# Deformable convolution, layer norm and top-2 expert feed-forward over image row groups

A Trainium2 kernel in raw Bass, and a series of changes to it. Each change is traced through the code, then its result is given.

The kernel walks groups of 512 tokens (eight image rows) through five stages, A, P, B, M and O, which lag the iteration by 0, 1, 9, 10 and 11. Stage A normalises channels and SP stores `xn` into the DRAM table `patch_table`; stage P computes offsets, corner weights and table indices into the 16-slot rings `idx_ring` and `w_ring`. In stage B the Pool queue gathers 36 samples per group into six `patch` slots, ScalarE and VectorE blend four corners into `samp`, and TensorE transposes and convolves them in PSUM. Stages M and O finish the second normalisation, begun in B, and run the top-2 router, eight experts and the output transpose. Every engine walks the same `segments`, and hand-written counting semaphores order producers and consumers.

## The inputs

The reference program's inputs, by name, type and shape:

~~~text
x: float32 [4, 256, 64, 64]
L0_conv_weight: float32 [256, 256, 3, 3]
L0_conv_bias: float32 [256]
L0_conv_p_weight: float32 [27, 256, 3, 3]
L0_conv_p_bias: float32 [27]
L0_ffn_router_w: float32 [8, 256]
L0_ffn_w1: float32 [8, 256, 256]
L0_ffn_b1: float32 [8, 256]
L0_ffn_w2: float32 [8, 256, 256]
L0_ffn_b2: float32 [8, 256]
~~~

## The kernel

This version passes the check below.

~~~python
from contextlib import ExitStack
import concourse.bass as bass
from concourse import mybir
F32 = mybir.dt.float32
I32 = mybir.dt.int32
ALU = mybir.AluOpType
ACT = mybir.ActivationFunctionType
AX = mybir.AxisListType.X
PT = 128
C = 256
CC = C // PT
HW = 64
TILES = 4
GT = TILES * PT
ROWS = GT // HW
GPI = HW // ROWS
TAPS = 9
OFF = 3 * TAPS
TW = HW + 2
TH = HW + 1
ENT = 2 * C
SAMP = TILES * TAPS
PAIRS = SAMP // 2
GRING = 6
SRING = 6
TRING = 3
E = 8
LN_C_EPS, LN_T_EPS = 1e-6, 1e-5
RING = 16
LAG_P, LAG_B, LAG_M, LAG_O = 1, 9, 10, 11
def build(nc, groups, xg, conv_w, conv_b, off_w, off_b, router_w, w1, b1, w2, b2,
          ident_c, stack_c, tapy_c, tapx_c, rowbase_c, idxbase_c, rev_c, out):
    images = groups // GPI
    table = nc.dram_tensor("patch_table", (images * TH * TW, ENT), F32, kind="Internal").ap()
    ctx = ExitStack()
    with ctx:
        def sb(name, shape, dt=F32):
            return ctx.enter_context(nc.sbuf_tensor(name, shape, dt))
        def bank(name, shape):
            return ctx.enter_context(nc.psum_tensor(name, shape, F32))
        def sem(name):
            return ctx.enter_context(nc.semaphore(name))
        convw = sb("convw", [PT, TAPS, CC, C])
        convb = sb("convb", [PT, C])
        offw = sb("offw", [PT, CC, 3, 3, 32])
        offb = sb("offb", [PT, TILES, OFF])
        rw = sb("rw", [PT, CC, E])
        w1s = sb("w1s", [PT, E, CC, C])
        w2s = sb("w2s", [PT, E, CC, C])
        b1s = sb("b1s", [PT, E, CC])
        b2s = sb("b2s", [E, C])
        ident = sb("ident", [PT, PT])
        stack = sb("stack", [96, OFF])
        tapy = sb("tapy", [PT, SAMP])
        tapx = sb("tapx", [PT, SAMP])
        rowbase = sb("rowbase", [PT, groups])
        idxbase = sb("idxbase", [PT, groups])
        rev = sb("rev", [PT, TILES, E])
        minus_half = sb("minus_half", [PT, TILES])
        zeros = sb("zeros", [PT, ENT])
        xa = sb("xa", [PT, CC, GT])
        xn = sb("xn", [PT, TILES, C])
        chan = sb("chan", [PT, CC, HW + 2, HW])
        st_a = sb("st_a", [PT, TILES, 6])
        mv_a = sb("mv_a", [PT, TILES, 2])
        ve_a = sb("ve_a", [PT, TILES])
        rs_a = sb("rs_a", [PT, TILES])
        shifted = sb("shifted", [96, ROWS, HW])
        po = sb("po", [PT, TILES, OFF])
        pos = sb("pos", [PT, 2, SAMP])
        cell_i = sb("cell_i", [PT, 2, SAMP], I32)
        cell = sb("cell", [PT, 2, SAMP])
        over = sb("over", [PT, 2, SAMP])
        hi_w = sb("hi_w", [PT, 2, SAMP])
        lo_w = sb("lo_w", [PT, 2, SAMP])
        mask = sb("mask", [PT, SAMP])
        my = sb("my", [PT, 2, SAMP])
        flat = sb("flat", [PT, SAMP])
        idx_ring = sb("idx_ring", [PT, RING, SAMP], I32)
        w_ring = sb("w_ring", [PT, RING, 4, SAMP])
        idx = sb("idx", [PT, SAMP], I32)
        w_act = sb("w_act", [PT, SAMP])
        w_dve = sb("w_dve", [PT, 3, SAMP])
        patch = sb("patch", [PT, GRING, 4 * C])
        samp = sb("samp", [PT, SRING, C])
        sampT = sb("sampT", [PT, TRING, 2, CC, PT])
        xb = sb("xb", [PT, CC, GT])
        x1 = sb("x1", [PT, TILES, C])
        z = sb("z", [PT, TILES, C])
        st_b = sb("st_b", [PT, 6])
        mv_b = sb("mv_b", [PT, 2])
        ve_b = sb("ve_b", [PT, 1])
        rs_b = sb("rs_b", [PT, 1])
        zT = sb("zT", [PT, CC, GT])
        lg = sb("lg", [PT, TILES, E])
        lg2 = sb("lg2", [PT, TILES, E])
        cand = sb("cand", [PT, TILES, E])
        hot1 = sb("hot1", [PT, TILES, E])
        hot2 = sb("hot2", [PT, TILES, E])
        ex = sb("ex", [PT, TILES, E])
        red = sb("red", [PT, 6, TILES])
        comb = sb("comb", [PT, TILES, E])
        combT = sb("combT", [E, TILES, PT])
        hT = sb("hT", [PT, 2, CC, GT])
        acc = sb("acc", [PT, TILES, C])
        outT = sb("outT", [PT, CC, GT])
        ps_t = [bank(f"ps_t{i}", [PT, 2, CC, PT]) for i in range(2)]
        ps_conv = [bank(f"ps_conv{i}", [PT, GT]) for i in range(2)]
        ps_m = bank("ps_m", [PT, GT])
        ps_h = bank("ps_h", [PT, GT])
        ps_y = [bank(f"ps_y{i}", [PT, GT]) for i in range(2)]
        s_ident = sem("s_ident")
        s_const = sem("s_const")
        s_zero = sem("s_zero")
        s_offw0 = sem("s_offw0")
        s_pad = sem("s_pad")
        s_xa = sem("s_xa")
        s_xb = sem("s_xb")
        s_tab = sem("s_tab")
        s_out = sem("s_out")
        s_patch = [sem(f"s_patch{i}") for i in range(GRING)]
        s_idx = sem("s_idx")
        s_a_tok = sem("s_a_tok")
        s_a_raw = sem("s_a_raw")
        s_a_norm = sem("s_a_norm")
        s_a_back = sem("s_a_back")
        s_a_rows = sem("s_a_rows")
        s_p_conv = sem("s_p_conv")
        s_p_shift = sem("s_p_shift")
        s_p_off = sem("s_p_off")
        s_p_po = sem("s_p_po")
        s_p_tanh = sem("s_p_tanh")
        s_p_done = sem("s_p_done")
        s_wact = sem("s_wact")
        s_first = sem("s_first")
        s_samp = sem("s_samp")
        s_trans = sem("s_trans")
        s_sampT = sem("s_sampT")
        s_conv = sem("s_conv")
        s_x1 = sem("s_x1")
        s_z = sem("s_z")
        s_xb_used = sem("s_xb_used")
        s_zt_t = sem("s_zt_t")
        s_zt = sem("s_zt")
        s_logit = sem("s_logit")
        s_lg = sem("s_lg")
        s_ex = sem("s_ex")
        s_comb = sem("s_comb")
        s_ct_t = sem("s_ct_t")
        s_ct = sem("s_ct")
        s_h = sem("s_h")
        s_g = sem("s_g")
        s_y = sem("s_y")
        s_acc = sem("s_acc")
        s_o_t = sem("s_o_t")
        s_o = sem("s_o")
        s_var_a = sem("s_var_a")
        s_rstd_a = sem("s_rstd_a")
        s_var = sem("s_var")
        s_rstd = sem("s_rstd")
        s_ve = sem("s_ve")
        s_ve_a = sem("s_ve_a")
        s_wdve = sem("s_wdve")
        s_acc0 = sem("s_acc0")
        s_seen_dve = sem("s_seen_dve")
        s_seen_pool = sem("s_seen_pool")
        s_st_a = sem("s_st_a")
        s_place = sem("s_place")
        s_blend = sem("s_blend")
        s_fin = sem("s_fin")
        s_top = sem("s_top")
        YUSES = TILES * (E + 1)
        YM = TILES * E
        CONSTS = [(convw, conv_w), (convb, conv_b.partition_broadcast(PT)), (rw, router_w), (w1s, w1), (w2s, w2),
                  (b1s, b1), (b2s, b2), (stack, stack_c), (tapy, tapy_c), (tapx, tapx_c),
                  (rowbase, rowbase_c), (idxbase, idxbase_c), (rev, rev_c)]
        N_CONST = len(CONSTS) + CC * 3 + TILES
        N_PAD = 4 + images - 1
        last = groups + LAG_O
        cuts = sorted({0, 1, 2, GPI, LAG_B, LAG_B + 1, LAG_B + 2, LAG_B + 3, groups, groups + 1, groups + LAG_B,
                       groups + LAG_B + 1, last})
        segments = [(a, b) for a, b in zip(cuts, cuts[1:])]
        def active(i):
            return {s: 0 <= i - lag < groups
                    for s, lag in (("A", 0), ("P", LAG_P), ("B", LAG_B), ("M", LAG_M), ("O", LAG_O))}
        def iterate(eng, body):
            for lo, hi in segments:
                if hi - lo == 1:
                    body(lo, active(lo))
                else:
                    with eng.Fori(lo, hi) as i:
                        body(i, active(lo))
        def wait(eng, semaphore, value):
            if not isinstance(value, int) or value > 0:
                eng.wait_ge(semaphore, value)
        def tile_of(s):
            return s // TAPS, s % TAPS
        ends_at = {(TAPS * t + TAPS - 1) // 2: t for t in range(TILES)}
        block = ctx.enter_context(nc.Block())
        @block.sync
        def _(sp):
            sp.dma_start(ident[:], ident_c).then_inc(s_ident, 16)
            for dst, src in CONSTS:
                sp.dma_start(dst[:], src).then_inc(s_const, 16)
            sp.wait_ge(s_offw0, 1)
            for cc in range(CC):
                for ky in range(3):
                    sp.dma_start(offw[:, cc, ky, :, 0:OFF], off_w[:, cc, ky]).then_inc(s_const, 16)
            for t in range(TILES):
                sp.dma_start(offb[:, t], off_b.partition_broadcast(PT)).then_inc(s_const, 16)
            sp.wait_ge(s_zero, 1)
            first = table[0:TH * TW].rearrange("(y x) e -> y x e", x=TW)
            sp.dma_start(first[0, 1:HW + 1, 0:C], zeros[0:HW, 0:C]).then_inc(s_pad, 16)
            sp.dma_start(first[HW, 1:HW + 1, C:ENT], zeros[0:HW, 0:C]).then_inc(s_pad, 16)
            sp.dma_start(first[:, 0, :], zeros[0:TH, :]).then_inc(s_pad, 16)
            sp.dma_start(first[:, TW - 1, :], zeros[0:TH, :]).then_inc(s_pad, 16)
            for b in range(1, images):
                rest = table[b * TH * TW:(b + 1) * TH * TW].rearrange("(x y) e -> x y e", x=TW)
                sp.dma_start(rest, zeros[0:TW].unsqueeze(1).broadcast_to([TW, TH, ENT])).then_inc(s_pad, 16)
            def body(i, on):
                a = i
                if isinstance(i, int) and i == GPI:
                    sp.wait_ge(s_pad, 16 * N_PAD)
                if on["A"]:
                    wait(sp, s_a_tok, 2 * a)
                    sp.dma_start(xa[:], xg[a]).then_inc(s_xa, 16)
                    wait(sp, s_a_norm, a + 1)
                    entries = table.rearrange("(y x) e -> y x e", x=TW)
                    for half in range(2):
                        for r in range(2):
                            y = a * ROWS + a // GPI + (r + 1 - half)
                            dst = entries[bass.ds(y, TILES, 2), 1:HW + 1, half * C:(half + 1) * C]
                            sp.dma_start(dst.rearrange("t x c -> x t c"),
                                         xn[HW * r:HW * r + HW]).then_inc(s_tab, 16)
                if on["O"]:
                    o = i - LAG_O
                    wait(sp, s_o, CC * o + CC)
                    sp.dma_start(out[o], outT[:]).then_inc(s_out, 16)
            iterate(sp, body)
            sp.wait_ge(s_out, 16 * groups)
            sp.wait_ge(s_tab, 64 * groups)
            sp.wait_ge(s_pad, 16 * N_PAD)
        @block.gpsimd
        def _(pool):
            nc.gpsimd.memset(zeros[:], 0.0).then_inc(s_zero, 1)
            nc.gpsimd.memset(minus_half[:], -0.5)
            nc.gpsimd.memset(offw[:], 0.0).then_inc(s_offw0, 1)
            nc.gpsimd.memset(shifted[:], 0.0)
            nc.gpsimd.memset(chan[:, :, 0:1], 0.0)
            nc.gpsimd.memset(chan[:, :, HW + 1:HW + 2], 0.0).then_inc(s_zero, 1)
            def body(i, on):
                a, g, m = i, i - LAG_B, i - LAG_M
                def rsqrt_tile(t, gg):
                    wait(pool, s_var, TILES * gg + t + 1)
                    wait(pool, s_z, TILES * gg + t)
                    pool.sem_inc(s_seen_pool, 1)
                    nc.gpsimd.tensor_scalar(ve_b[:], mv_b[:, 1:2], LN_T_EPS, None, ALU.add).then_inc(s_ve, 1)
                    wait(pool, s_ve, TILES * gg + t + 1)
                    nc.gpsimd.tensor_tensor(rs_b[:], ve_b[:], minus_half[:, 0:1], ALU.pow).then_inc(s_rstd, 1)
                def rsqrt_channels():
                    wait(pool, s_var_a, a + 1)
                    wait(pool, s_a_norm, a)
                    pool.sem_inc(s_seen_pool, 1)
                    nc.gpsimd.tensor_scalar(ve_a[:], mv_a[:, :, 1], LN_C_EPS, None, ALU.add).then_inc(s_ve_a, 1)
                    wait(pool, s_ve_a, a + 1)
                    nc.gpsimd.tensor_tensor(rs_a[:], ve_a[:], minus_half[:], ALU.pow).then_inc(s_rstd_a, 1)
                if not on["B"]:
                    if on["M"]:
                        rsqrt_tile(TILES - 1, m)
                    if on["A"]:
                        rsqrt_channels()
                    return
                wait(pool, s_p_done, g + 1)
                for slot in range(GRING):
                    wait(pool, s_patch[slot], 16 * (SAMP // GRING) * g)
                nc.gpsimd.tensor_copy(idx[:], idx_ring[:, g % RING]).then_inc(s_idx, 1)
                wait(pool, s_idx, g + 1)
                wait(pool, s_tab, 64 * GPI * (g // GPI) + 64 * GPI)
                wait(pool, s_xb_used, g)
                pool.dma_start(xb[:], xg[g]).then_inc(s_xb, 16)
                for s in range(SAMP):
                    pool.wait_ge(s_pad, 16 * N_PAD)
                    wait(pool, s_samp, SAMP * g + s - GRING + 1)
                    pool.sem_inc(s_seen_pool, 1)
                    nc.gpsimd.indirect_dma_start(
                        patch[:, s % GRING], None, table,
                        bass.IndirectOffsetOnAxis(idx[:, s:s + 1], 0)).then_inc(s_patch[s % GRING], 16)
                    if s == 7 and on["M"]:
                        rsqrt_tile(TILES - 1, m)
                    if s == 13 and on["A"]:
                        rsqrt_channels()
                    if s in (19, 27, 35):
                        rsqrt_tile((19, 27, 35).index(s), g)
            iterate(pool, body)
        @block.scalar
        def _(act):
            act.wait_ge(s_zero, 2)
            def body(i, on):
                a, p, g, m, o = i, i - LAG_P, i - LAG_B, i - LAG_M, i - LAG_O
                if isinstance(i, int) and i == LAG_P:
                    act.wait_ge(s_const, 16 * N_CONST)
                def first_corner(j):
                    for s in (2 * j, 2 * j + 1):
                        wait(act, s_patch[s % GRING], 16 * (SAMP // GRING) * g + 16 * (s // GRING) + 16)
                        wait(act, s_trans, PAIRS * g + j - SRING // 2 + 1)
                        nc.scalar.activation(samp[:, s % SRING], patch[:, s % GRING, 0:C], ACT.Copy,
                                             scale=w_act[:, s:s + 1]).then_inc(s_first, 1)
                def keep_pair(j):
                    wait(act, s_trans, PAIRS * g + j + 1)
                    wait(act, s_conv, PAIRS * g + j - TRING + 1)
                    nc.scalar.copy(sampT[:, j % TRING], ps_t[j % 2][:]).then_inc(s_sampT, 1)
                def gelu(e, fc):
                    wait(act, s_h, CC * E * m + CC * e + fc + 1)
                    wait(act, s_y, YUSES * m + TILES * e if e >= 2 else YUSES * (m - 1) + TILES * (E + e))
                    nc.scalar.activation(hT[:, e % 2, fc], ps_h[:], ACT.Gelu,
                                         bias=b1s[:, e, fc:fc + 1]).then_inc(s_g, 1)
                if on["B"]:
                    wait(act, s_p_done, g + 1)
                    wait(act, s_first, SAMP * g)
                    nc.scalar.copy(w_act[:], w_ring[:, g % RING, 0]).then_inc(s_wact, 1)
                    wait(act, s_wact, g + 1)
                    first_corner(0)
                for j in range(PAIRS):
                    first_half = j >= 3 and j % 2 == 1 and on["M"]
                    if on["B"] and j + 1 < PAIRS:
                        first_corner(j + 1)
                    if first_half:
                        gelu((j - 3) // 2, 0)
                    if on["B"]:
                        keep_pair(j)
                    if first_half:
                        gelu((j - 3) // 2, 1)
                    if j in (0, 2) and on["A"]:
                        q = j // 2
                        wait(act, s_a_tok, 2 * a + q + 1)
                        wait(act, s_tab, 64 * a)
                        wait(act, s_a_back, 2 * a)
                        nc.scalar.copy(xn[:, 2 * q:2 * q + 2].rearrange("p t c -> p (t c)"),
                                       ps_m[:]).then_inc(s_a_raw, 1)
                    if j == 1 and on["M"]:
                        for cc in range(CC):
                            wait(act, s_zt_t, CC * m + cc + 1)
                            wait(act, s_h, CC * E * m)
                            nc.scalar.copy(zT[:, cc], (ps_h, ps_m)[cc][:]).then_inc(s_zt, 1)
                    if j in (3, 4) and on["O"]:
                        cc = j - 3
                        wait(act, s_out, 16 * o)
                        wait(act, s_o_t, CC * o + cc + 1)
                        nc.scalar.copy(outT[:, cc], ps_m[:]).then_inc(s_o, 1)
                    if j == 3 and on["M"]:
                        wait(act, s_lg, m + 1)
                        nc.scalar.activation(ex[:], ex[:], ACT.Exp).then_inc(s_ex, 1)
                    if j in (5, 6) and on["A"]:
                        q = j - 5
                        wait(act, s_a_back, 2 * a + q + 1)
                        wait(act, s_p_conv, a - 1)
                        row = (a % GPI) * ROWS + 1 + 4 * q
                        dst = chan[:, :, bass.ds(row, 4), :].rearrange("p c r w -> p c (r w)")
                        nc.scalar.copy(dst, ps_m[:].rearrange("p (c n) -> p c n", c=CC)).then_inc(s_a_rows, 1)
                    if j == 8 and on["P"]:
                        wait(act, s_p_conv, p + 1)
                        wait(act, s_p_off, p)
                        ps = ps_m[:].rearrange("p (r w) -> p r w", w=HW)
                        nc.scalar.copy(shifted[0:32, :, 1:HW], ps[0:32, :, 0:HW - 1])
                        nc.scalar.copy(shifted[32:64, :, :], ps[32:64, :, :])
                        nc.scalar.copy(shifted[64:96, :, 0:HW - 1], ps[64:96, :, 1:HW]).then_inc(s_p_shift, 1)
                    if j == 11 and on["P"]:
                        wait(act, s_p_po, p + 1)
                        wait(act, s_p_done, p)
                        nc.scalar.activation(mask[:].rearrange("p (t k) -> p t k", t=TILES), po[:, :, 2 * TAPS:OFF],
                                             ACT.Tanh, scale=0.5).then_inc(s_p_tanh, 1)
            iterate(act, body)
        @block.vector
        def _(dve):
            def body(i, on):
                a, p, g, m, o = i, i - LAG_P, i - LAG_B, i - LAG_M, i - LAG_O
                if isinstance(i, int) and i == LAG_P:
                    dve.wait_ge(s_const, 16 * N_CONST)
                def chain(semaphore, per_group, group, done=0):
                    links = [done]
                    def link(ins):
                        links[0] += 1
                        assert links[0] <= per_group
                        ins.then_inc(semaphore, 1)
                        wait(dve, semaphore, per_group * group + links[0])
                    return link
                def blend(j):
                    pair = (2 * j, 2 * j + 1)
                    for c in range(1, 4):
                        for s in pair:
                            src = patch[:, s % GRING, c * C:(c + 1) * C]
                            if c == 1:
                                wait(dve, s_patch[s % GRING], 16 * (SAMP // GRING) * g + 16 * (s // GRING) + 16)
                                wait(dve, s_first, SAMP * g + s + 1)
                            else:
                                wait(dve, s_blend, 2 * SAMP * g + 4 * j + 2 * (c - 2) + (s % 2) + 1)
                            ins = nc.vector.scalar_tensor_tensor(
                                samp[:, s % SRING], src, w_dve[:, c - 1, s:s + 1], samp[:, s % SRING],
                                ALU.mult, ALU.add)
                            ins.then_inc(s_samp if c == 3 else s_blend, 1)
                def finish_tile(t, gg):
                    wait(dve, s_conv, PAIRS * gg + (TAPS * t + TAPS - 1) // 2 + 1)
                    ins = nc.vector.tensor_tensor(x1[:, t], ps_conv[t % 2][:, 0:C], convb[:], ALU.add)
                    ins.then_inc(s_x1, 1)
                    wait(dve, s_x1, TILES * gg + t + 1)
                    nc.vector.bn_stats(st_b[:], x1[:, t]).then_inc(s_fin, 1)
                    wait(dve, s_fin, TILES * gg + t + 1)
                    dve.sem_inc(s_seen_dve, 1)
                    nc.vector.bn_aggr(mv_b[:], st_b[:]).then_inc(s_var, 1)
                def norm_tile(t, gg):
                    wait(dve, s_var, TILES * gg + t + 1)
                    wait(dve, s_rstd, TILES * gg + t + 1)
                    wait(dve, s_zt_t, CC * gg)
                    nc.vector.tensor_scalar(z[:, t], x1[:, t], mv_b[:, 0:1], rs_b[:], ALU.subtract,
                                            ALU.mult).then_inc(s_z, 1)
                    wait(dve, s_z, TILES * gg + t + 1)
                def add_expert(e, mm):
                    for t in range(TILES):
                        use = TILES * (e + 1) + t
                        wait(dve, s_y, YUSES * mm + use + 1)
                        wait(dve, s_acc, YUSES * mm + use - TILES + 1)
                        nc.vector.scalar_tensor_tensor(acc[:, t], ps_y[use % 2][:, 0:C], comb[:, t, e:e + 1], acc[:, t],
                                                       ALU.mult, ALU.add).then_inc(s_acc, 1)
                def channel_stats():
                    wait(dve, s_a_raw, 2 * a + 2)
                    for t in range(TILES):
                        ins = nc.vector.bn_stats(st_a[:, t], xn[:, t])
                    ins.then_inc(s_st_a, 1)
                    wait(dve, s_st_a, a + 1)
                    dve.sem_inc(s_seen_dve, 1)
                    for t in range(TILES):
                        ins = nc.vector.bn_aggr(mv_a[:, t], st_a[:, t])
                    ins.then_inc(s_var_a, 1)
                def norm_channels():
                    wait(dve, s_var_a, a + 1)
                    wait(dve, s_rstd_a, a + 1)
                    for t in range(TILES):
                        ins = nc.vector.tensor_scalar(xn[:, t], xn[:, t], mv_a[:, t, 0:1], rs_a[:, t:t + 1],
                                                      ALU.subtract, ALU.mult)
                    ins.then_inc(s_a_norm, 1)
                def top2():
                    then = chain(s_top, 20, m)
                    wait(dve, s_logit, m + 1)
                    wait(dve, s_acc, YUSES * m)
                    then(nc.vector.tensor_copy(lg[:], ps_y[0][:, 0:TILES * E].rearrange("p (t e) -> p t e", e=E)))
                    def over_experts(r):
                        return red[:, r].unsqueeze(2).broadcast_to([PT, TILES, E])
                    then(nc.vector.tensor_reduce(red[:, 0], lg[:], AX, ALU.max))
                    nc.vector.tensor_tensor(ex[:], lg[:], over_experts(0), ALU.subtract).then_inc(s_lg, 1)
                    then(nc.vector.tensor_tensor(cand[:], lg[:], over_experts(0), ALU.is_equal))
                    then(nc.vector.tensor_tensor(cand[:], cand[:], rev[:], ALU.mult))
                    then(nc.vector.tensor_reduce(red[:, 1], cand[:], AX, ALU.max))
                    then(nc.vector.tensor_tensor(hot1[:], cand[:], over_experts(1), ALU.is_equal))
                    then(nc.vector.scalar_tensor_tensor(lg2[:], hot1[:], -3.0e38, lg[:], ALU.mult, ALU.add))
                    then(nc.vector.tensor_reduce(red[:, 1], lg2[:], AX, ALU.max))
                    then(nc.vector.tensor_tensor(cand[:], lg2[:], over_experts(1), ALU.is_equal))
                    then(nc.vector.tensor_tensor(cand[:], cand[:], rev[:], ALU.mult))
                    then(nc.vector.tensor_reduce(red[:, 1], cand[:], AX, ALU.max))
                    then(nc.vector.tensor_tensor(hot2[:], cand[:], over_experts(1), ALU.is_equal))
                    then(nc.vector.tensor_tensor(hot1[:], hot1[:], hot2[:], ALU.add))
                    wait(dve, s_ex, m + 1)
                    then(nc.vector.tensor_reduce(red[:, 2], ex[:], AX, ALU.add))
                    then(nc.vector.reciprocal(red[:, 2], red[:, 2]))
                    then(nc.vector.tensor_tensor(ex[:], ex[:], over_experts(2), ALU.mult))
                    then(nc.vector.tensor_tensor(ex[:], ex[:], hot1[:], ALU.mult))
                    then(nc.vector.tensor_reduce(red[:, 3], ex[:], AX, ALU.add))
                    then(nc.vector.tensor_scalar(red[:, 3], red[:, 3], 1e-12, None, ALU.max))
                    then(nc.vector.reciprocal(red[:, 3], red[:, 3]))
                    nc.vector.tensor_tensor(comb[:], ex[:], over_experts(3), ALU.mult).then_inc(s_comb, 1)
                    wait(dve, s_comb, m + 1)
                def place_samples():
                    then = chain(s_place, 12, p)
                    wait(dve, s_p_off, p + 1)
                    wait(dve, s_p_tanh, p)
                    nc.vector.tensor_tensor(po[:], ps_m[:, 0:TILES * 32].rearrange(
                        "p (t k) -> p t k", k=32)[:, :, 0:OFF], offb[:], ALU.add).then_inc(s_p_po, 1)
                    wait(dve, s_p_po, p + 1)
                    def tk(ap):
                        return ap.rearrange("p (t k) -> p t k", t=TILES)
                    nc.vector.scalar_tensor_tensor(tk(pos[:, 0]), tk(tapy[:]), rowbase[:, bass.ds(p, 1)],
                                                   po[:, :, 0:2 * TAPS:2], ALU.add, ALU.add)
                    then(nc.vector.tensor_tensor(tk(pos[:, 1]), tk(tapx[:]), po[:, :, 1:2 * TAPS:2], ALU.add))
                    then(nc.vector.tensor_scalar(pos[:], pos[:], -1.0, float(HW), ALU.max, ALU.min))
                    then(nc.vector.tensor_copy(cell_i[:], pos[:]))
                    then(nc.vector.tensor_copy(cell[:], cell_i[:]))
                    then(nc.vector.tensor_tensor(over[:], cell[:], pos[:], ALU.is_gt))
                    then(nc.vector.tensor_tensor(cell[:], cell[:], over[:], ALU.subtract))
                    then(nc.vector.tensor_scalar(cell[:], cell[:], float(HW - 1), None, ALU.min))
                    then(nc.vector.tensor_tensor(hi_w[:], pos[:], cell[:], ALU.subtract))
                    then(nc.vector.tensor_scalar(lo_w[:], hi_w[:], -1.0, 1.0, ALU.mult, ALU.add))
                    wait(dve, s_p_tanh, p + 1)
                    then(nc.vector.tensor_scalar(mask[:], mask[:], 0.5, 0.5, ALU.mult, ALU.add))
                    nc.vector.tensor_tensor(my[:, 0], lo_w[:, 0], mask[:], ALU.mult)
                    then(nc.vector.tensor_tensor(my[:, 1], hi_w[:, 0], mask[:], ALU.mult))
                    then(nc.vector.scalar_tensor_tensor(flat[:], cell[:, 0], float(TW), cell[:, 1], ALU.mult, ALU.add))
                    for c in range(4):
                        nc.vector.tensor_tensor(w_ring[:, p % RING, c], my[:, c % 2],
                                                (lo_w if c < 2 else hi_w)[:, 1], ALU.mult)
                    nc.vector.tensor_scalar(idx_ring[:, p % RING], flat[:], idxbase[:, bass.ds(p, 1)], None,
                                            ALU.add).then_inc(s_p_done, 1)
                if on["B"]:
                    wait(dve, s_p_done, g + 1)
                    wait(dve, s_samp, SAMP * g)
                    nc.vector.tensor_copy(w_dve[:], w_ring[:, g % RING, 1:4]).then_inc(s_wdve, 1)
                    wait(dve, s_wdve, g + 1)
                for j in range(PAIRS):
                    if on["B"]:
                        blend(j)
                    if j == 0 and on["M"]:
                        finish_tile(TILES - 1, m)
                    if j == 1 and on["M"]:
                        norm_tile(TILES - 1, m)
                    if j in (1, 2) and on["O"]:
                        add_expert(E - 3 + j, o)
                    if j == 3 and on["A"]:
                        channel_stats()
                    if j == 3 and on["M"]:
                        top2()
                    if j == 4 and on["A"]:
                        norm_channels()
                    if j == 5 and on["M"]:
                        wait(dve, s_o_t, CC * m)
                        nc.vector.tensor_tensor(acc[:], x1[:], z[:], ALU.add).then_inc(s_acc0, 1)
                        wait(dve, s_ct_t, m + 1)
                        nc.vector.tensor_copy(combT[:].rearrange("p t n -> p (t n)"), ps_y[1][0:E]).then_inc(s_ct, 1)
                        wait(dve, s_acc0, m + 1)
                    if j == 6 and on["M"]:
                        for t in range(TILES):
                            wait(dve, s_y, YUSES * m + t + 1)
                            nc.vector.tensor_tensor(acc[:, t], ps_y[t % 2][:, 0:C], acc[:, t],
                                                    ALU.add).then_inc(s_acc, 1)
                    if j >= 7 and j % 2 == 1 and on["M"]:
                        add_expert((j - 7) // 2, m)
                    if on["B"] and j - 2 in ends_at:
                        finish_tile(ends_at[j - 2], g)
                    if on["B"] and (j - 4 in ends_at or j == PAIRS - 1):
                        norm_tile(ends_at.get(j - 4, 2), g)
                    if j == 11 and on["P"]:
                        place_samples()
            iterate(dve, body)
        @block.tensor
        def _(pe):
            pe.wait_ge(s_ident, 16)
            def body(i, on):
                a, p, g, m, o = i, i - LAG_P, i - LAG_B, i - LAG_M, i - LAG_O
                if isinstance(i, int) and i == LAG_P:
                    pe.wait_ge(s_const, 16 * N_CONST)
                    pe.wait_ge(s_zero, 2)
                def transpose_pair(j):
                    wait(pe, s_samp, SAMP * g + 2 * j + 2)
                    wait(pe, s_sampT, PAIRS * g + j - 1)
                    for h in range(2):
                        for cc in range(CC):
                            ins = nc.tensor.transpose(ps_t[j % 2][:, h, cc],
                                                      samp[:, (2 * j + h) % SRING, cc * PT:(cc + 1) * PT], ident[:])
                    ins.then_inc(s_trans, 1)
                def convolve_pair(j):
                    wait(pe, s_sampT, PAIRS * g + j + 1)
                    for h in range(2):
                        t, k = tile_of(2 * j + h)
                        dst = ps_conv[t % 2][:, 0:C]
                        if k == 0:
                            wait(pe, s_x1, TILES * g + t - 1)
                            if t == 0:
                                wait(pe, s_xb, 16 * g + 16)
                            for cc in range(CC):
                                ins = nc.tensor.matmul(dst[:, cc * PT:(cc + 1) * PT], xb[:, cc, t * PT:(t + 1) * PT],
                                                       ident[:], start=(cc == 0), stop=False, is_transpose=True,
                                                       skip_group_check=True)
                            if t == TILES - 1:
                                ins.then_inc(s_xb_used, 1)
                        for cc in range(CC):
                            ins = nc.tensor.matmul(dst, sampT[:, j % TRING, h, cc], convw[:, k, cc],
                                                   start=False, stop=(k == TAPS - 1 and cc == CC - 1),
                                                   skip_group_check=True)
                    ins.then_inc(s_conv, 1)
                def first_product(e, fc):
                    wait(pe, s_g, CC * E * m + CC * e + fc)
                    wait(pe, s_zt, CC * m + CC)
                    for cc in range(CC):
                        ins = nc.tensor.matmul(ps_h[:], w1s[:, e, cc, fc * PT:(fc + 1) * PT], zT[:, cc],
                                               start=(cc == 0), stop=(cc == CC - 1))
                    ins.then_inc(s_h, 1)
                def second_product(e, mm):
                    wait(pe, s_g, CC * E * mm + CC * e + CC)
                    for t in range(TILES):
                        use = TILES * (e + 1) + t
                        wait(pe, s_acc, YUSES * mm + use - 1)
                        for fc in range(CC):
                            ins = nc.tensor.matmul(ps_y[use % 2][:, 0:C], hT[:, e % 2, fc, t * PT:(t + 1) * PT],
                                                   w2s[:, e, fc], start=(fc == 0), stop=(fc == CC - 1))
                        ins.then_inc(s_y, 1)
                def misc_bank_free():
                    wait(pe, s_p_po, min(p, groups) if isinstance(i, int) else (p if on["P"] else groups))
                for j in range(PAIRS):
                    first_half = j >= 3 and j % 2 == 1 and on["M"]
                    if first_half:
                        first_product((j - 3) // 2, 0)
                    if on["B"]:
                        if j:
                            convolve_pair(j - 1)
                        transpose_pair(j)
                    if first_half:
                        first_product((j - 3) // 2, 1)
                    if j in (0, 1) and on["O"]:
                        second_product(E - 2 + j, o)
                    if j in (0, 2) and on["A"]:
                        q = j // 2
                        wait(pe, s_xa, 16 * a + 16)
                        wait(pe, s_a_rows, 2 * a)
                        misc_bank_free()
                        wait(pe, s_a_raw, 2 * a + q)
                        if q and on["M"]:
                            wait(pe, s_zt, CC * m + CC)
                        for t in (2 * q, 2 * q + 1):
                            for cc in range(CC):
                                col = (t % 2) * C + cc * PT
                                ins = nc.tensor.transpose(ps_m[:, col:col + PT],
                                                          xa[:, cc, t * PT:(t + 1) * PT], ident[:])
                        ins.then_inc(s_a_tok, 1)
                    if j == 1 and on["M"]:
                        wait(pe, s_z, TILES * m + TILES)
                        wait(pe, s_g, CC * E * m)
                        if on["A"]:
                            wait(pe, s_a_raw, 2 * a + 1)
                        misc_bank_free()
                        wait(pe, s_o, CC * (m - 1))
                        for cc in range(CC):
                            for t in range(TILES):
                                ins = nc.tensor.transpose((ps_h, ps_m)[cc][:, t * PT:(t + 1) * PT],
                                                          z[:, t, cc * PT:(cc + 1) * PT], ident[:])
                            ins.then_inc(s_zt_t, 1)
                    if j == 2 and on["M"]:
                        wait(pe, s_zt, CC * m + CC)
                        wait(pe, s_acc, YUSES * m)
                        for t in range(TILES):
                            for cc in range(CC):
                                ins = nc.tensor.matmul(ps_y[0][:, t * E:(t + 1) * E], zT[:, cc, t * PT:(t + 1) * PT],
                                                       rw[:, cc], start=(cc == 0), stop=(cc == CC - 1))
                        ins.then_inc(s_logit, 1)
                    if j in (3, 4) and on["O"]:
                        cc = j - 3
                        wait(pe, s_acc, YUSES * o + YUSES)
                        if on["A"]:
                            wait(pe, s_a_raw, 2 * a + 2)
                        if on["M"]:
                            wait(pe, s_zt, CC * m + CC)
                        misc_bank_free()
                        wait(pe, s_o, CC * o + cc)
                        for t in range(TILES):
                            ins = nc.tensor.transpose(ps_m[:, t * PT:(t + 1) * PT],
                                                      acc[:, t, cc * PT:(cc + 1) * PT], ident[:])
                        ins.then_inc(s_o_t, 1)
                    if j == 4 and on["M"]:
                        wait(pe, s_comb, m + 1)
                        for t in range(TILES):
                            ins = nc.tensor.transpose(ps_y[1][0:E, t * PT:(t + 1) * PT], comb[:, t], ident[:])
                        ins.then_inc(s_ct_t, 1)
                    if j == 5 and on["M"]:
                        wait(pe, s_ct, m + 1)
                        for t in range(TILES):
                            if t >= 2:
                                wait(pe, s_acc, YUSES * m + t - 1)
                            nc.tensor.matmul(ps_y[t % 2][:, 0:C], combT[:, t], b2s[:], start=True,
                                             stop=True).then_inc(s_y, 1)
                    if j in (5, 6) and on["A"]:
                        q = j - 5
                        wait(pe, s_a_norm, a + 1)
                        if on["O"]:
                            wait(pe, s_o, CC * o + CC)
                        wait(pe, s_a_rows, 2 * a + q)
                        for t in (2 * q, 2 * q + 1):
                            for cc in range(CC):
                                col = cc * 2 * PT + (t % 2) * PT
                                ins = nc.tensor.transpose(ps_m[:, col:col + PT],
                                                          xn[:, t, cc * PT:(cc + 1) * PT], ident[:])
                        ins.then_inc(s_a_back, 1)
                    if j >= 6 and j % 2 == 0 and on["M"]:
                        second_product((j - 6) // 2, m)
                    if j == 8 and on["P"]:
                        wait(pe, s_a_rows, 2 * a + 2 if on["A"] else 2 * groups)
                        if on["O"]:
                            wait(pe, s_o, CC * o + CC)
                        misc_bank_free()
                        for n, (ky, cc) in enumerate((ky, cc) for ky in range(3) for cc in range(CC)):
                            row = (p % GPI) * ROWS + ky
                            src = chan[:, cc, bass.ds(row, ROWS), :].rearrange("p r w -> p (r w)")
                            ins = nc.tensor.matmul(ps_m[0:96], offw[:, cc, ky].rearrange("p x o -> p (x o)"), src,
                                                   start=(n == 0), stop=(n == 5))
                        ins.then_inc(s_p_conv, 1)
                    if j == 10 and on["P"]:
                        wait(pe, s_p_shift, p + 1)
                        for t in range(TILES):
                            lhs = shifted[:, 2 * t:2 * t + 2, :].rearrange("p r w -> p (r w)")
                            ins = nc.tensor.matmul(ps_m[:, t * 32:t * 32 + OFF], lhs, stack[:],
                                                   start=True, stop=True)
                        ins.then_inc(s_p_off, 1)
                if on["B"]:
                    convolve_pair(PAIRS - 1)
            iterate(pe, body)
def run_inputs(np, x, L0_conv_weight, L0_conv_bias, L0_conv_p_weight, L0_conv_p_bias,
               L0_ffn_router_w, L0_ffn_w1, L0_ffn_b1, L0_ffn_w2, L0_ffn_b2):
    groups = x.shape[0] * GPI
    p = np.arange(PT)
    t, k = np.arange(SAMP) // TAPS, np.arange(SAMP) % TAPS
    g = np.arange(groups)
    f32 = np.float32
    every = np.ones((PT, 1), f32)
    arrays = {
        "xg": x.reshape(-1, CC, PT, GPI, GT).transpose(0, 3, 2, 1, 4).reshape(groups, PT, CC, GT),
        "conv_w": L0_conv_weight.reshape(C, CC, PT, TAPS).transpose(2, 3, 1, 0),
        "conv_b": L0_conv_bias,
        "off_w": L0_conv_p_weight.reshape(OFF, CC, PT, 3, 3).transpose(2, 1, 3, 4, 0),
        "off_b": L0_conv_p_bias.reshape(OFF),
        "router_w": L0_ffn_router_w.reshape(E, CC, PT).transpose(2, 1, 0),
        "w1": L0_ffn_w1.reshape(E, CC, PT, C).transpose(2, 0, 1, 3),
        "b1": L0_ffn_b1.reshape(E, CC, PT).transpose(2, 0, 1),
        "w2": L0_ffn_w2.reshape(E, CC, PT, C).transpose(2, 0, 1, 3),
        "b2": L0_ffn_b2,
        "ident_c": np.eye(PT, dtype=f32),
        "stack_c": np.vstack([np.eye(32, OFF, dtype=f32)] * 3),
        "tapy_c": every * (2 * t + k // 3).astype(f32),
        "tapx_c": (p[:, None] % HW + k % 3 - 1).astype(f32),
        "rowbase_c": ((g % GPI) * ROWS + p[:, None] // HW - 1).astype(f32),
        "idxbase_c": every * ((g // GPI) * (TH * TW) + TW + 1).astype(f32),
        "rev_c": np.ones((PT, TILES, 1), f32) * (E - np.arange(E)).astype(f32),
    }
    return groups, {n: np.ascontiguousarray(a) for n, a in arrays.items()}
def kernel(**inputs):
    import numpy as np
    import concourse.bacc as bacc
    from concourse.bass_utils import run_bass_kernel_spmd
    groups, arrays = run_inputs(np, **{n: np.asarray(a) for n, a in inputs.items()})
    nc = bacc.Bacc("TRN2", target_bir_lowering=False, num_devices=1)
    args = [nc.dram_tensor(n, a.shape, mybir.dt.from_np(a.dtype), kind="ExternalInput").ap()
            for n, a in arrays.items()]
    out = nc.dram_tensor("out", (groups, PT, CC, GT), F32, kind="ExternalOutput").ap()
    build(nc, groups, *args, out)
    r = run_bass_kernel_spmd(nc, [arrays], core_ids=[0]).results[0]["out"]
    return r.reshape(-1, GPI, PT, CC, GT).transpose(0, 3, 2, 1, 4).reshape(inputs["x"].shape)
~~~

## The check

Each version is built for the chip and then run in the instruction-level simulator with its race detector on. The run must end, and the outputs must be finite and agree with the reference within bounds. A version can fail by a data race (a PSUM bank conflict among them), a semaphore race, a deadlock, NaN or inf, wrong values, a read of memory that it has not written, or a refusal by the build. The simulator fills memory that was never written with NaN and refuses most reads of bytes that still belong to an earlier tile.

## Change 1, to the kernel above

~~~diff
--- before.py
+++ after.py
@@ -175,9 +175,9 @@
                   (b1s, b1), (b2s, b2), (stack, stack_c), (tapy, tapy_c), (tapx, tapx_c),
                   (rowbase, rowbase_c), (idxbase, idxbase_c), (rev, rev_c)]
         N_CONST = len(CONSTS) + CC * 3 + TILES
-        N_PAD = 4 + images - 1
+        N_PAD = 4 * images
         last = groups + LAG_O
-        cuts = sorted({0, 1, 2, GPI, LAG_B, LAG_B + 1, LAG_B + 2, LAG_B + 3, groups, groups + 1, groups + LAG_B,
+        cuts = sorted({0, 1, 2, LAG_B, LAG_B + 1, LAG_B + 2, LAG_B + 3, groups, groups + 1, groups + LAG_B,
                        groups + LAG_B + 1, last})
         segments = [(a, b) for a, b in zip(cuts, cuts[1:])]
         def active(i):
@@ -209,18 +209,14 @@
             for t in range(TILES):
                 sp.dma_start(offb[:, t], off_b.partition_broadcast(PT)).then_inc(s_const, 16)
             sp.wait_ge(s_zero, 1)
-            first = table[0:TH * TW].rearrange("(y x) e -> y x e", x=TW)
-            sp.dma_start(first[0, 1:HW + 1, 0:C], zeros[0:HW, 0:C]).then_inc(s_pad, 16)
-            sp.dma_start(first[HW, 1:HW + 1, C:ENT], zeros[0:HW, 0:C]).then_inc(s_pad, 16)
-            sp.dma_start(first[:, 0, :], zeros[0:TH, :]).then_inc(s_pad, 16)
-            sp.dma_start(first[:, TW - 1, :], zeros[0:TH, :]).then_inc(s_pad, 16)
-            for b in range(1, images):
-                rest = table[b * TH * TW:(b + 1) * TH * TW].rearrange("(x y) e -> x y e", x=TW)
-                sp.dma_start(rest, zeros[0:TW].unsqueeze(1).broadcast_to([TW, TH, ENT])).then_inc(s_pad, 16)
+            for b in range(images):
+                t4 = table[b * TH * TW:(b + 1) * TH * TW].rearrange("(y x) e -> y x e", x=TW)
+                sp.dma_start(t4[0, 1:HW + 1, 0:C], zeros[0:HW, 0:C]).then_inc(s_pad, 16)
+                sp.dma_start(t4[HW, 1:HW + 1, C:ENT], zeros[0:HW, 0:C]).then_inc(s_pad, 16)
+                sp.dma_start(t4[:, 0, :], zeros[0:TH, :]).then_inc(s_pad, 16)
+                sp.dma_start(t4[:, TW - 1, :], zeros[0:TH, :]).then_inc(s_pad, 16)
             def body(i, on):
                 a = i
-                if isinstance(i, int) and i == GPI:
-                    sp.wait_ge(s_pad, 16 * N_PAD)
                 if on["A"]:
                     wait(sp, s_a_tok, 2 * a)
                     sp.dma_start(xa[:], xg[a]).then_inc(s_xa, 16)
@@ -251,16 +247,16 @@
             def body(i, on):
                 a, g, m = i, i - LAG_B, i - LAG_M
                 def rsqrt_tile(t, gg):
+                    pool.wait_ge(s_zero, 2)
                     wait(pool, s_var, TILES * gg + t + 1)
                     wait(pool, s_z, TILES * gg + t)
-                    pool.sem_inc(s_seen_pool, 1)
                     nc.gpsimd.tensor_scalar(ve_b[:], mv_b[:, 1:2], LN_T_EPS, None, ALU.add).then_inc(s_ve, 1)
                     wait(pool, s_ve, TILES * gg + t + 1)
                     nc.gpsimd.tensor_tensor(rs_b[:], ve_b[:], minus_half[:, 0:1], ALU.pow).then_inc(s_rstd, 1)
                 def rsqrt_channels():
+                    pool.wait_ge(s_zero, 2)
                     wait(pool, s_var_a, a + 1)
                     wait(pool, s_a_norm, a)
-                    pool.sem_inc(s_seen_pool, 1)
                     nc.gpsimd.tensor_scalar(ve_a[:], mv_a[:, :, 1], LN_C_EPS, None, ALU.add).then_inc(s_ve_a, 1)
                     wait(pool, s_ve_a, a + 1)
                     nc.gpsimd.tensor_tensor(rs_a[:], ve_a[:], minus_half[:], ALU.pow).then_inc(s_rstd_a, 1)
@@ -281,7 +277,6 @@
                 for s in range(SAMP):
                     pool.wait_ge(s_pad, 16 * N_PAD)
                     wait(pool, s_samp, SAMP * g + s - GRING + 1)
-                    pool.sem_inc(s_seen_pool, 1)
                     nc.gpsimd.indirect_dma_start(
                         patch[:, s % GRING], None, table,
                         bass.IndirectOffsetOnAxis(idx[:, s:s + 1], 0)).then_inc(s_patch[s % GRING], 16)
@@ -404,8 +399,8 @@
                     ins.then_inc(s_x1, 1)
                     wait(dve, s_x1, TILES * gg + t + 1)
                     nc.vector.bn_stats(st_b[:], x1[:, t]).then_inc(s_fin, 1)
+                    dve.wait_ge(s_ident, 16)
                     wait(dve, s_fin, TILES * gg + t + 1)
-                    dve.sem_inc(s_seen_dve, 1)
                     nc.vector.bn_aggr(mv_b[:], st_b[:]).then_inc(s_var, 1)
                 def norm_tile(t, gg):
                     wait(dve, s_var, TILES * gg + t + 1)
@@ -422,12 +417,13 @@
                         nc.vector.scalar_tensor_tensor(acc[:, t], ps_y[use % 2][:, 0:C], comb[:, t, e:e + 1], acc[:, t],
                                                        ALU.mult, ALU.add).then_inc(s_acc, 1)
                 def channel_stats():
+                    dve.wait_ge(s_ident, 16)
                     wait(dve, s_a_raw, 2 * a + 2)
                     for t in range(TILES):
                         ins = nc.vector.bn_stats(st_a[:, t], xn[:, t])
                     ins.then_inc(s_st_a, 1)
+                    dve.wait_ge(s_ident, 16)
                     wait(dve, s_st_a, a + 1)
-                    dve.sem_inc(s_seen_dve, 1)
                     for t in range(TILES):
                         ins = nc.vector.bn_aggr(mv_a[:, t], st_a[:, t])
                     ins.then_inc(s_var_a, 1)
~~~

The change zeroes only the border entries of every image's table, drops the `GPI` cut and the sync wait there, and removes the `s_seen_pool` and `s_seen_dve` increments, adding waits on `s_zero` and `s_ident`. Two things are to be checked: whether the border writes and the `xn` stores cover `patch_table` without overlap, and whether every instruction after a removed increment stays behind its waits.

Each image owns 65 by 66 entries of two 256-channel halves, 8580 half-entries. The `xn` stores put half 0 at pixel row + 1 (rows 1 to 64) and half 1 at the pixel row (0 to 63), at x 1 to 64: 8 groups × 512 tokens × 2 = 8192. The border DMAs write half 0 of row 0 (64), half 1 of row 64 (64) and columns 0 and 65 in full (130 each), 388 in all. 8192 + 388 = 8580 with none written twice, so stores and borders need no mutual order. `16 * N_PAD` equals the `4 * images` increments of 16. With two or more images, A and P are on and B is off throughout the segment from 2 to 9.

Each removed increment stood between a wait and its instruction in one stream. The waits on `s_z`, `s_a_norm`, `s_samp`, `s_fin` and `s_st_a` remain there and hold the sequencer. `s_zero` reaches 2 from Pool's prologue and `s_ident` reaches 16 from SP's first DMA; neither line waits for anything, so the added waits pass.

Verdict: it passes the check.

Result: the version passed the check.

## Change 2, on top of change 1

~~~diff
--- before.py
+++ after.py
@@ -247,16 +247,16 @@
             def body(i, on):
                 a, g, m = i, i - LAG_B, i - LAG_M
                 def rsqrt_tile(t, gg):
-                    pool.wait_ge(s_zero, 2)
                     wait(pool, s_var, TILES * gg + t + 1)
                     wait(pool, s_z, TILES * gg + t)
+                    pool.sem_inc(s_seen_pool, 1)
                     nc.gpsimd.tensor_scalar(ve_b[:], mv_b[:, 1:2], LN_T_EPS, None, ALU.add).then_inc(s_ve, 1)
                     wait(pool, s_ve, TILES * gg + t + 1)
                     nc.gpsimd.tensor_tensor(rs_b[:], ve_b[:], minus_half[:, 0:1], ALU.pow).then_inc(s_rstd, 1)
                 def rsqrt_channels():
-                    pool.wait_ge(s_zero, 2)
                     wait(pool, s_var_a, a + 1)
                     wait(pool, s_a_norm, a)
+                    pool.sem_inc(s_seen_pool, 1)
                     nc.gpsimd.tensor_scalar(ve_a[:], mv_a[:, :, 1], LN_C_EPS, None, ALU.add).then_inc(s_ve_a, 1)
                     wait(pool, s_ve_a, a + 1)
                     nc.gpsimd.tensor_tensor(rs_a[:], ve_a[:], minus_half[:], ALU.pow).then_inc(s_rstd_a, 1)
@@ -399,8 +399,8 @@
                     ins.then_inc(s_x1, 1)
                     wait(dve, s_x1, TILES * gg + t + 1)
                     nc.vector.bn_stats(st_b[:], x1[:, t]).then_inc(s_fin, 1)
-                    dve.wait_ge(s_ident, 16)
                     wait(dve, s_fin, TILES * gg + t + 1)
+                    dve.sem_inc(s_seen_dve, 1)
                     nc.vector.bn_aggr(mv_b[:], st_b[:]).then_inc(s_var, 1)
                 def norm_tile(t, gg):
                     wait(dve, s_var, TILES * gg + t + 1)
@@ -422,8 +422,8 @@
                     for t in range(TILES):
                         ins = nc.vector.bn_stats(st_a[:, t], xn[:, t])
                     ins.then_inc(s_st_a, 1)
-                    dve.wait_ge(s_ident, 16)
                     wait(dve, s_st_a, a + 1)
+                    dve.sem_inc(s_seen_dve, 1)
                     for t in range(TILES):
                         ins = nc.vector.bn_aggr(mv_a[:, t], st_a[:, t])
                     ins.then_inc(s_var_a, 1)
~~~

The change takes the `s_zero` waits out of `rsqrt_tile` and `rsqrt_channels` and two `s_ident` waits out of `finish_tile` and `channel_stats`, and puts the `s_seen_pool` and `s_seen_dve` increments back there. Two things are to be checked: whether the `minus_half` reads stay ordered after its memset, and whether each `bn_aggr` starts only after the `bn_stats` writes to `st_a` or `st_b` have landed.

The `minus_half` memset is Pool's second instruction, and the last `chan` memset raises `s_zero` to 2. The Trainium skill's GPSIMD page says each core takes instructions in turn and completion needs all eight cores, so a count of 2 covers `minus_half`. `act.wait_ge(s_zero, 2)` precedes every ScalarE copy; `channel_stats` waits for `s_a_raw` from those copies, and `rsqrt_channels` waits for the resulting `s_var_a`. That runs from iteration 0, while `rsqrt_tile` first runs at iteration 9 on the same stream. Both reads of `minus_half` stay behind the memset.

`finish_tile` issues one `bn_stats` into `st_b` with `.then_inc(s_fin, 1)`, four per group, and waits for `TILES * gg + t + 1`, its own increment. `channel_stats` writes `st_a[:, 0]` to `st_a[:, 3]`; the fourth raises `s_st_a`, the wait is `a + 1`, and VectorE's queue is strict FIFO. The restored `sem_inc` comes after each wait in the stream, so `bn_aggr` is dispatched only once the statistics have landed.

Verdict: it passes the check.

Result: the version passed the check.

## Change 3, on top of change 1

This one passes the check and is taken as given; later changes start from it.

~~~diff
--- before.py
+++ after.py
@@ -162,8 +162,6 @@
         s_ve_a = sem("s_ve_a")
         s_wdve = sem("s_wdve")
         s_acc0 = sem("s_acc0")
-        s_seen_dve = sem("s_seen_dve")
-        s_seen_pool = sem("s_seen_pool")
         s_st_a = sem("s_st_a")
         s_place = sem("s_place")
         s_blend = sem("s_blend")
~~~

## Change 4, on top of change 3

~~~diff
--- before.py
+++ after.py
@@ -173,9 +173,9 @@
                   (b1s, b1), (b2s, b2), (stack, stack_c), (tapy, tapy_c), (tapx, tapx_c),
                   (rowbase, rowbase_c), (idxbase, idxbase_c), (rev, rev_c)]
         N_CONST = len(CONSTS) + CC * 3 + TILES
-        N_PAD = 4 * images
+        N_PAD = 4 + images - 1
         last = groups + LAG_O
-        cuts = sorted({0, 1, 2, LAG_B, LAG_B + 1, LAG_B + 2, LAG_B + 3, groups, groups + 1, groups + LAG_B,
+        cuts = sorted({0, 1, 2, GPI, LAG_B, LAG_B + 1, LAG_B + 2, LAG_B + 3, groups, groups + 1, groups + LAG_B,
                        groups + LAG_B + 1, last})
         segments = [(a, b) for a, b in zip(cuts, cuts[1:])]
         def active(i):
~~~

The change sets `N_PAD` to `4 + images - 1` and adds `GPI` to the cuts of the iteration range, leaving the padding DMAs as they are. Two things are to be checked: whether `16 * N_PAD` on `s_pad` means that every border write to `patch_table` has landed before a gather reads it, and whether the segments around `GPI` keep the same stages active on all engines.

The sync prologue still runs `for b in range(images)` with four border DMAs per image, each `.then_inc(s_pad, 16)`: 64 * `images` in all. With `N_PAD = 4 + images - 1`, `pool.wait_ge(s_pad, 16 * N_PAD)` asks for 48 + 16 * `images`. For two images that is 80 of 128, and each further image widens the gap by 48. SP issues these DMAs with no wait between them, and the Trainium skill's DMA page says completion is not FIFO per issuing engine. The threshold can be met by increments of different border DMAs, a later image's as well as the first's. The preceding `s_tab` wait counts only `xn` stores.

At the new cut, with two or more images, iteration 8 has A and P on and B, M and O off, as in the rest of 2 to 8, and all engines share `segments`; that place holds.

SP's tail wait on `s_pad` has the same shortfall but stands behind `s_out`, which needs the gathers. The Pool wait is met first, and its count does not identify which border writes have landed: a semaphore race.

Verdict: it fails with a semaphore race.

Result: the version failed with a semaphore race.

~~~text
SemaphoreRace: Pool (I-328) waits for semaphore $104 s_pad >= 112, which can be met by SP (I-80) (incremented it to 48), SP (I-81) (incremented it to 64), SP (I-82) (incremented it to 80), SP (I-83) (incremented it to 96), SP (I-84) (incremented it to 112) and also by SP (I-89) (incremented it to 192), SP (I-90) (incremented it to 208), SP (I-91) (incremented it to 224), SP (I-92) (incremented it to 240), SP (I-93) (incremented it to 256): on hardware the wait may pass after either.
~~~
